# A change to a kernel

A Trainium2 kernel in Tile for eight cores. Each change is traced through the code before it is run; then its result is given, and at the end why.

## The inputs

From the reference program:

~~~python
kernel_name = 'mk_recurrent_d2_jaxref_r8_0e2e03'
~~~

The reference program's inputs, by name, type and shape, before any split over the cores:

~~~text
L0_attn_x: bfloat16 [32, 256, 128]
L0_attn_Wg_w: bfloat16 [128, 128]
L0_attn_Wg_b: bfloat16 [128]
L0_attn_Wr_w: bfloat16 [128, 128]
L0_attn_Wr_b: bfloat16 [128]
L0_attn_Wk_w: bfloat16 [128, 128]
L0_attn_Wk_b: bfloat16 [128]
L0_attn_Wv_w: bfloat16 [128, 128]
L0_attn_Wv_b: bfloat16 [128]
L0_attn_Wo_w: bfloat16 [128, 128]
L0_attn_Wo_b: bfloat16 [128]
L0_attn_mg: bfloat16 [128]
L0_attn_mr: bfloat16 [128]
L0_attn_mk: bfloat16 [128]
L0_attn_mv: bfloat16 [128]
L0_attn_w: bfloat16 [16, 8]
L0_attn_u: bfloat16 [16, 8]
L0_ffn_W1: bfloat16 [8, 128, 512]
L0_ffn_b1: bfloat16 [8, 512]
L0_ffn_W2: bfloat16 [8, 512, 128]
L0_ffn_b2: bfloat16 [8, 128]
L1_attn_Wqkv: bfloat16 [384, 128]
L1_attn_Wproj: bfloat16 [128, 128]
L1_attn_bproj: bfloat16 [128]
L1_ffn_gate_w: bfloat16 [8, 128]
L1_ffn_gate_b: bfloat16 [8]
L1_ffn_w1: bfloat16 [8, 128, 128]
L1_ffn_b1: bfloat16 [8, 128]
L1_ffn_w2: bfloat16 [8, 128, 128]
L1_ffn_b2: bfloat16 [8, 128]
L1_ffn_w3: bfloat16 [8, 128, 128]
L1_ffn_b3: bfloat16 [8, 128]
~~~

## The kernel

This version passes the check below.

~~~python
import ml_dtypes
import numpy as np
from contextlib import ExitStack
import concourse.bass as bass
from concourse import mybir
A = mybir.AluOpType
F = mybir.ActivationFunctionType
X = mybir.AxisListType.X
BF = mybir.dt.bfloat16
F16 = mybir.dt.float16
F32 = mybir.dt.float32
FR = mybir.dt.float32r
I32 = mybir.dt.int32
E = 8
CHUNKS = [(0, 0, 2, 4), (1, 0, 1, 2), (1, 1, 1, 2)]
ACT_H2 = (1, 5)
DVE_RELU = [{(e, 3) for e in range(E)} | {(e, 1) for e in range(4, E)}] + [{(e, k) for e in range(E) for k in (1, 3)}] * 2
def input_shard_spec():
    return {"L0_attn_x": (("core_a", "core_b", "hbm"), None, None)}
def _consts32():
    ident = np.eye(128, dtype=np.float32)
    blk = np.kron(np.eye(16), np.ones((8, 8))).astype(np.float32) / 8.0
    z = np.zeros((128, 112), np.float32)
    z[np.arange(128), 48 + np.arange(128) // 8] = 1.0 / 8.0
    sel_t = np.zeros((128, 4, 128), np.float32)
    for q in range(4):
        sel_t[16 * q + np.arange(128) // 8, q, np.arange(128)] = 1.0
    iota = np.tile(np.arange(8, dtype=np.float32), (128, 8))
    sel = np.tile((np.eye(8, dtype=np.float32) - 0.5).reshape(1, 64), (128, 1))
    return ident, np.concatenate([ident - blk, z, sel_t.reshape(128, 512), iota, 8 - iota, sel], axis=1)
def _consts16():
    sel = np.repeat(np.eye(8), 128, axis=1)
    return sel.astype(np.float16)
def kernel(tc, ins, outs):
    nc = tc.nc
    v, s, g, t, sy = nc.vector, nc.scalar, nc.gpsimd, nc.tensor, nc.sync
    eye, rest = _consts32()
    c_eye = nc.inline_tensor(eye, name="identity")
    c32 = nc.inline_tensor(rest, name="consts_f32")
    c16 = nc.inline_tensor(_consts16(), name="consts_f16")
    with ExitStack() as ctx:
        sb = ctx.enter_context(tc.sbuf_pool(name="sb", bufs=1))
        ck = ctx.enter_context(tc.sbuf_pool(name="ck", bufs=2))
        wk = ctx.enter_context(tc.sbuf_pool(name="wk", bufs=2))
        hp = ctx.enter_context(tc.sbuf_pool(name="hp", bufs=9))
        dr = ctx.enter_context(tc.tile_pool(name="dr", bufs=2, space=bass.MemoryType.DRAM))
        psh = ctx.enter_context(tc.psum_pool(name="psh", bufs=3))
        psy = ctx.enter_context(tc.psum_pool(name="psy", bufs=1))
        psm = ctx.enter_context(tc.psum_pool(name="psm", bufs=2))
        psa = ctx.enter_context(tc.psum_pool(name="psa", bufs=2))
        def pm(name="m"):
            return psm.tile([128, 512], F32, name=name, tag="m")
        def pa(name="a"):
            return psa.tile([128, 512], F32, name=name, tag="a")
        def ph(name="h"):
            return psh.tile([128, 512], F32, name=name, tag="h")
        def py(name):
            return psy.tile([128, 512], F32, name=name, tag="y")
        dq = [sy, s]
        xall = sb.tile([128, 2, 4, 128], BF, name="xall")
        x2 = ins["L0_attn_x"][:, :, :].rearrange("b n d -> (b n) d")
        sy.dma_start(out=xall[:, 0], in_=x2[0:512, :].rearrange("(p i) d -> p i d", i=4))
        sy.dma_start(out=xall[:, 1].rearrange("p (b i) d -> p b i d", b=2), in_=x2[512:1024, :].rearrange("(b p i) d -> p b i d", b=2, i=2))
        xs_ = [xall[:, 0], xall[:, 1]]
        xch = [xall[:, 0], xall[:, 1, 0:2], xall[:, 1, 2:4]]
        def tok(ap, c):
            if c == 0:
                return ap.rearrange("f (p i) -> f i p", i=4)
            return ap.rearrange("f (b p i) -> f b i p", b=2, i=2)
        def tokt(ap, c, i):
            return tok(ap, c)[:, i, :] if c == 0 else tok(ap, c)[:, i // 2, i % 2, :]
        identf = sb.tile([128, 128], F32, name="identf")
        s.dma_start(out=identf[:], in_=c_eye[:, :])
        identf = identf[:]
        W1 = sb.tile([128, E, 512], FR, name="W1")
        rows = sb.tile([32, 128], BF, name="rows")
        rowsrc = ["L0_attn_mk", "L0_attn_mv", "L0_attn_mr", "L0_attn_mg", "L0_attn_Wk_b", "L0_attn_Wv_b", "L0_attn_Wr_b", "L0_attn_Wg_b", "L0_attn_Wo_b", "L1_attn_bproj"]
        def load_w1(e):
            g.dma_start(out=W1[:, e:e + 2, :], in_=ins["L0_ffn_W1"][e:e + 2, :, :].rearrange("e d f -> d e f"))
        def load_row(n, q):
            q.dma_start(out=rows[n:n + 1, :], in_=ins[rowsrc[n]][:].unsqueeze(0))
        wnat = sb.tile([128, 6, 128], BF, name="wnat")
        wsrc = ["L0_attn_Wk_w", "L0_attn_Wv_w", "L0_attn_Wr_w", "L0_attn_Wg_w", "L0_attn_Wo_w", "L1_attn_Wproj"]
        for n in range(4):
            sy.dma_start(out=wnat[:, n, :], in_=ins[wsrc[n]][:, :])
        for n in range(8):
            load_row(n, g)
        sy.dma_start(out=rows[10:11, :], in_=ins["L0_attn_w"][:, :].rearrange("h d -> (h d)").unsqueeze(0))
        sy.dma_start(out=rows[11:12, :], in_=ins["L0_attn_u"][:, :].rearrange("h d -> (h d)").unsqueeze(0))
        load_w1(0)
        sy.dma_start(out=rows[12:20, :], in_=ins["L1_ffn_b1"][:, :])
        sy.dma_start(out=rows[20:28, :], in_=ins["L1_ffn_b2"][:, :])
        load_row(8, sy)
        load_row(9, sy)
        NR = 28
        b1n = sb.tile([8, 512], BF, name="b1n")
        sy.dma_start(out=b1n[:], in_=ins["L0_ffn_b1"][:, :])
        k16 = sb.tile([8, 8, 128], F16, name="k16")
        sy.dma_start(out=k16[:], in_=c16[:, :].rearrange("e (f p) -> e f p", f=8))
        k32 = sb.tile([128, 944], FR, name="k32")
        s.dma_start(out=k32[:, 752:944].bitcast(F32), in_=c32[:, 752:944])
        s.dma_start(out=k32[:, 0:752].bitcast(F32), in_=c32[:, 0:752])
        center = k32[:, 0:128]
        zsel = k32[:, 128:240]
        selT = k32[0:64, 240:752].rearrange("p (q f) -> p q f", q=4)
        iota8 = k32[:, 752:816].bitcast(F32).rearrange("p (a e) -> p a e", e=8)
        riota = k32[:, 816:848].bitcast(F32).rearrange("p (a e) -> p a e", e=8)
        halfsel = k32[:, 880:944].bitcast(F32).rearrange("p (a e) -> p a e", e=8)
        load_w1(2)
        W2 = sb.tile([128, E, 4, 128], BF, name="W2")
        for e in range(0, E, 4):
            sy.dma_start(out=W2[:, e:e + 4, :, :], in_=ins["L0_ffn_W2"][e:e + 4, :, :].rearrange("e (p c) d -> p e c d", c=4))
        load_w1(4)
        load_w1(6)
        for n in range(4, 6):
            sy.dma_start(out=wnat[:, n, :], in_=ins[wsrc[n]][:, :])
        b2r = sb.tile([8, 128], BF, name="b2r")
        sy.dma_start(out=b2r[:], in_=ins["L0_ffn_b2"][:, :])
        b3r = sb.tile([8, 128], BF, name="b3r")
        sy.dma_start(out=b3r[:], in_=ins["L1_ffn_b3"][:, :])
        gwn = sb.tile([8, 128], BF, name="gwn")
        sy.dma_start(out=gwn[:], in_=ins["L1_ffn_gate_w"][:, :])
        gb = sb.tile([1, 8], FR, name="gb")
        wqkvn = sb.tile([128, 3, 128], BF, name="wqkvn")
        sy.dma_start(out=wqkvn[:], in_=ins["L1_attn_Wqkv"][:, :].rearrange("(a p) m -> p a m", p=128))
        w1r = sb.tile([128, E, 128], FR, name="w1r")
        ew = sb.tile([128, 2, E, 128], BF, name="ew")
        ones32 = sb.tile([1, 128], F32, name="ones32")
        v.memset(ones32[:], 1.0)
        warm = sb.tile([128, 512], BF, name="warm")
        v.memset(warm[:], 0.0)
        for n in range(18):
            p = ph("warm")
            t.matmul(p[:], lhsT=warm[:, 0:128], rhs=warm[:], start=True, stop=True)
        kid = sb.tile([128, 256], BF, name="kid")
        s.activation(out=kid[:, 0:128], in_=identf, func=F.Copy)
        s.activation(out=kid[:, 128:256], in_=identf, func=F.Copy, scale=-1.0)
        ident, nident = kid[:, 0:128], kid[:, 128:256]
        ones1 = sb.tile([1, 128], FR, name="ones1")
        v.tensor_copy(out=ones1[:], in_=ones32[:])
        dec = sb.tile([128, 512], F32, name="dec")
        g.memset(dec[:], 1.0)
        g.memset(dec[:].rearrange("p (b n) -> p b n", b=2)[:, :, 0], 0.0)
        def rsqrt(out, var, n, eps, tag):
            P = var.shape[0]
            ve = wk.tile([P, n], F32, name="ve", tag=tag + "ve")
            v.tensor_scalar(out=ve[:], in0=var, scalar1=float(eps), scalar2=None, op0=A.add)
            sh = wk.tile([P, n], I32, name="sh", tag=tag + "sh")
            v.tensor_scalar(out=sh[:], in0=ve[:].bitcast(I32), scalar1=1, scalar2=None, op0=A.logical_shift_right)
            y = wk.tile([P, n], F32, name="y", tag=tag + "y")
            v.tensor_scalar(out=y[:].bitcast(I32), in0=sh[:], scalar1=-1.0, scalar2=float(0x5F1FFFF9), op0=A.mult, op1=A.add)
            a = wk.tile([P, n], F32, name="a", tag=tag + "a")
            K = 0.703952253
            v.tensor_tensor(out=a[:], in0=y[:], in1=y[:], op=A.mult)
            v.scalar_tensor_tensor(out=a[:], in0=a[:], scalar=-1.0, in1=ve[:], op0=A.mult, op1=A.mult)
            v.scalar_tensor_tensor(out=y[:], in0=a[:], scalar=2.38924456, in1=y[:], op0=A.add, op1=A.mult)
            v.tensor_tensor(out=a[:], in0=y[:], in1=y[:], op=A.mult)
            v.scalar_tensor_tensor(out=a[:], in0=a[:], scalar=-0.5 * K ** 3, in1=ve[:], op0=A.mult, op1=A.mult)
            v.scalar_tensor_tensor(out=out, in0=a[:], scalar=1.5 * K, in1=y[:], op0=A.add, op1=A.mult)
        def stats(xins, tag):
            n = sum(x.shape[1] for x in xins)
            st = wk.tile([128, n, 6], F32, name="st", tag=tag + "st")
            mv = wk.tile([128, n, 2], F32, name="mv", tag=tag + "mv")
            for i in range(n):
                v.bn_stats(st[:, i, :], xins[i // 4][:, i % 4, :])
            for i in range(n):
                v.bn_aggr(mv[:, i, :], st[:, i, :])
            rs = wk.tile([128, n], F32, name="rs", tag=tag + "rs")
            rsqrt(rs[:], mv[:, :, 1], n, 1e-5, tag)
            return mv, rs
        def normalise(xin, dst, mv, rs, tag):
            ni = xin.shape[1]
            nm = wk.tile([128, ni], F32, name="nm", tag=tag + "nm")
            v.scalar_tensor_tensor(out=nm[:], in0=mv[:, :, 0], scalar=-1.0, in1=rs, op0=A.mult, op1=A.mult)
            for i in range(ni):
                if i % 2:
                    s.activation(out=dst[:, i, :], in_=xin[:, i, :], func=F.Identity, scale=rs[:, i:i + 1], bias=nm[:, i:i + 1])
                else:
                    v.tensor_scalar(out=dst[:, i, :], in0=xin[:, i, :], scalar1=mv[:, i, 0:1], scalar2=rs[:, i:i + 1], op0=A.subtract, op1=A.mult)
        mv0, rs0 = stats(xs_, "l0")
        xTs, mTs, mBs = [], [], []
        hv, ha, hr, ht = (wk.tile([128, 8], F32, name=n) for n in ("hv", "ha", "hr", "ht"))
        for c in range(2):
            v.tensor_tensor(out=hv[:, 4 * c:4 * c + 4], in0=xs_[c][:, :, 0], in1=xs_[c][:, :, 1], op=A.add)
        v.scalar_tensor_tensor(out=hv[:], in0=mv0[:, :, 0], scalar=-2.0, in1=hv[:], op0=A.mult, op1=A.add)
        v.tensor_tensor(out=hv[:], in0=hv[:], in1=rs0[:], op=A.mult)
        v.scalar_tensor_tensor(out=ha[:], in0=hv[:], scalar=-1.0, in1=hv[:], op0=A.mult, op1=A.max)
        v.tensor_scalar(out=hr[:], in0=ha[:], scalar1=8388608.0, scalar2=8388608.0, op0=A.add, op1=A.subtract)
        v.tensor_tensor(out=ht[:], in0=hr[:], in1=ha[:], op=A.is_gt)
        v.tensor_tensor(out=hr[:], in0=hr[:], in1=ht[:], op=A.subtract)
        v.tensor_scalar(out=ht[:], in0=hv[:], scalar1=0.0, scalar2=2.0, op0=A.is_ge, op1=A.mult)
        v.scalar_tensor_tensor(out=hr[:], in0=ht[:], scalar=-1.0, in1=hr[:], op0=A.add, op1=A.mult)
        v.tensor_scalar(out=ht[:], in0=hr[:], scalar1=3.5, scalar2=0.125, op0=A.subtract, op1=A.mult)
        v.tensor_scalar(out=ht[:], in0=ht[:], scalar1=12582912.0, scalar2=12582912.0, op0=A.add, op1=A.subtract)
        v.scalar_tensor_tensor(out=hr[:], in0=ht[:], scalar=-8.0, in1=hr[:], op0=A.mult, op1=A.add)
        oh = wk.tile([128, 8, 8], F32, name="oh")
        v.tensor_tensor(out=oh[:], in0=hr[:].unsqueeze(2).broadcast_to([128, 8, 8]), in1=iota8, op=A.is_equal)
        m0 = wk.tile([128, 8, 8], BF, name="m0")
        v.tensor_tensor(out=m0[:, :, 1:8], in0=oh[:, :, 1:8], in1=oh[:, :, 0:7], op=A.add)
        v.tensor_tensor(out=m0[:, :, 0:1], in0=oh[:, :, 0:1], in1=oh[:, :, 7:8], op=A.add)
        for c in range(2):
            xn = ck.tile([128, 4, 128], F32, name="xn")
            normalise(xs_[c], xn, mv0[:, 4 * c:4 * c + 4, :], rs0[:, 4 * c:4 * c + 4], "l0")
            xT = ck.tile([128, 2, 258], FR, name="xT")
            p = pa("xTp")
            for i in range(4):
                t.transpose(tokt(p[:], c, i), xn[:, i, :], identf)
            s.activation(out=xT[:, 0, 1:257], in_=p[:, 0:256], func=F.Copy)
            v.tensor_copy(out=xT[:, 1, 1:257], in_=p[:, 256:512])
            v.tensor_copy(out=xT[:, :, 0:1], in_=xT[:, :, 256:257])
            xTs.append(xT)
        rT = sb.tile([128, 32], F32, name="rT")
        p = psy.tile([128, 1024], BF, name="tr1", tag="y")
        t.transpose(p[:, 0:NR], rows[0:NR, :], ident[0:NR, 0:NR])
        for c in range(4):
            t.transpose(p[:, 32 + 8 * c:40 + 8 * c], b1n[:].rearrange("e (f c) -> e c f", c=4)[:, c, :], ident[0:8, 0:8])
        v.tensor_copy(out=rT[:, 0:NR], in_=p[:, 0:NR])
        b1T = sb.tile([128, 4, 8], F32, name="b1T")
        v.tensor_copy(out=b1T[:], in_=p[:, 32:64].rearrange("p (c e) -> p c e", c=4))
        rb1 = sb.tile([128, 4, 8], F16, name="rb1")
        v.tensor_scalar(out=rb1[:], in0=b1T[:], scalar1=0.0, scalar2=None, op0=A.max)
        bsel = sb.tile([128, 4, E, E], F16, name="bsel")
        for c in range(4):
            v.tensor_tensor(out=bsel[:, c], in0=rb1[:, c, :].unsqueeze(2).broadcast_to([128, E, E]), in1=halfsel, op=A.mult)
        nb2T = sb.tile([128, 8], F32, name="nb2T")
        v.tensor_scalar(out=nb2T[:], in0=rT[:, 20:28], scalar1=-1.0, scalar2=None, op0=A.mult)
        omm = sb.tile([128, 4], F32, name="omm")
        v.tensor_scalar(out=omm[:], in0=rT[:, 0:4], scalar1=-1.0, scalar2=1.0, op0=A.mult, op1=A.add)
        decc = sb.tile([128, 2], F32, name="decc")
        s.activation(out=decc[:, 0:1], in_=rT[:, 10:11], func=F.Exp)
        s.activation(out=decc[:, 1:2], in_=decc[:, 0:1], func=F.Exp, scale=-1.0)
        v.tensor_scalar(out=dec[:], in0=dec[:], scalar1=decc[:, 1:2], scalar2=None, op0=A.mult)
        bsc = sb.tile([128, 3], F32, name="bsc")
        v.tensor_scalar(out=bsc[:, 0:1], in0=rT[:, 7:8], scalar1=0.5, scalar2=None, op0=A.mult)
        v.tensor_scalar(out=bsc[:, 1:2], in0=rT[:, 8:9], scalar1=0.25, scalar2=None, op0=A.mult)
        v.tensor_scalar(out=bsc[:, 2:3], in0=rT[:, 9:10], scalar1=0.5, scalar2=None, op0=A.mult)
        p = psh.tile([128, 1024], BF, name="tr2", tag="h")
        for n in range(4):
            t.transpose(p[:, n * 128:(n + 1) * 128], wnat[:, n, :], ident)
        wmix = sb.tile([128, 4, 2, 128], FR, name="wmix")
        for n in range(4):
            s.activation(out=wmix[:, n, 0, :], in_=p[:, n * 128:(n + 1) * 128], func=F.Copy, scale=rT[:, n:n + 1])
            s.activation(out=wmix[:, n, 1, :], in_=p[:, n * 128:(n + 1) * 128], func=F.Copy, scale=omm[:, n:n + 1])
        woT = sb.tile([128, 128], FR, name="woT")
        wpT = sb.tile([128, 128], BF, name="wpT")
        bsel2 = sb.tile([128, E, E], BF, name="bsel2")
        g.memset(bsel2[:], 0.0)
        for e in range(8):
            if e not in ACT_H2:
                g.tensor_copy(out=bsel2[:, e, e:e + 1], in_=rT[:, 20 + e:21 + e])
        for c in range(2):
            p = pm("mTp")
            for i in range(4):
                t.matmul(tokt(p[0:8, 0:512], c, i), lhsT=m0[:, 4 * c + i, :], rhs=ident, start=True, stop=True)
            mT = ck.tile([8, 512], F16, name="mT")
            v.tensor_copy(out=mT[:], in_=p[0:8, 0:512])
            mB = ck.tile([128, E, 512], F16, name="mB", tag="bB", bufs=3)
            if c == 0:
                for e in range(E):
                    p = ph("mBp")
                    t.matmul(p[:], lhsT=k16[:, e, :], rhs=mT[:], start=True, stop=True)
                    if e % 4 == 3:
                        v.tensor_copy(out=mB[:, e, :], in_=p[:])
                    else:
                        s.activation(out=mB[:, e, :], in_=p[:], func=F.Copy)
            else:
                md = dr.tile([8, 512], F16, name="md")
                sy.dma_start(out=md[:], in_=mT[:])
                for q in range(2):
                    sy.dma_start(out=mB[:, 4 * q:4 * q + 4, :], in_=md[4 * q:4 * q + 4, :].rearrange("e n -> (e n)").unsqueeze(0).broadcast_to([128, 2048]).rearrange("p (e n) -> p e n", e=4))
            mTs.append(mT)
            mBs.append(mB)
        def proj(n, c):
            ps = (pa if n % 2 else pm)("proj")
            t.matmul(ps[:], lhsT=wmix[:, n, 0, :], rhs=xTs[c][:, :, 1:257], start=True, stop=False)
            t.matmul(ps[:], lhsT=wmix[:, n, 1, :], rhs=xTs[c][:, :, 0:256], start=False, stop=True)
            return ps
        def attn0(c):
            kp = proj(0, c)
            kf = wk.tile([128, 512], F32, name="kf", tag="f", bufs=10)
            s.activation(out=kf[:], in_=kp[:], func=F.Identity, bias=rT[:, 4:5])
            vp = proj(1, c)
            kv = wk.tile([128, 512], F32, name="kv", tag="f", bufs=10)
            v.scalar_tensor_tensor(out=kv[:], in0=vp[:], scalar=rT[:, 5:6], in1=kf[:], op0=A.add, op1=A.mult)
            acc = wk.tile([128, 512], F32, name="acc", tag="f", bufs=10)
            v.tensor_tensor_scan(out=acc[:], data0=dec[:], data1=kv[:], initial=0.0, op0=A.mult, op1=A.add)
            v.scalar_tensor_tensor(out=acc[:], in0=kv[:], scalar=rT[:, 11:12], in1=acc[:], op0=A.mult, op1=A.add)
            rp = proj(2, c)
            rw = wk.tile([128, 512], FR, name="rw", tag="f", bufs=10)
            v.scalar_tensor_tensor(out=rw[:], in0=rp[:], scalar=rT[:, 6:7], in1=acc[:], op0=A.add, op1=A.mult)
            gp = proj(3, c)
            tg = wk.tile([128, 512], F32, name="tg", tag="f", bufs=10)
            s.activation(out=tg[:], in_=gp[:], func=F.Tanh, bias=bsc[:, 0:1], scale=0.5)
            cp = pm("cp")
            t.matmul(cp[:], lhsT=center, rhs=rw[:], start=True, stop=True)
            sq = wk.tile([128, 512], FR, name="sq", tag="f", bufs=10)
            s.activation(out=sq[:], in_=cp[:], func=F.Square)
            cent = wk.tile([128, 512], F32, name="cent", tag="f", bufs=10)
            v.scalar_tensor_tensor(out=cent[:], in0=tg[:], scalar=1.0, in1=cp[:], op0=A.add, op1=A.mult)
            vp = pa("varp")
            for q in range(4):
                t.matmul(vp[0:64, 0:128], lhsT=zsel[:, 48 - 16 * q:112 - 16 * q], rhs=sq[:, q * 128:(q + 1) * 128], start=q == 0, stop=q == 3)
            rstd = wk.tile([64, 128], FR, name="rstd")
            rsqrt(rstd[:], vp[0:64, 0:128], 128, 1e-5, "gn")
            rp = pm("rsp")
            for q in range(4):
                t.matmul(rp[:, q * 128:(q + 1) * 128], lhsT=selT[:, q, :], rhs=rstd[:], start=True, stop=True)
            o1 = ck.tile([128, 512], FR, name="o1")
            v.tensor_tensor(out=o1[:], in0=cent[:], in1=rp[:], op=A.mult)
            return o1
        def consts0():
            p = pm("ce0p")
            t.matmul(p[0:8, 0:128], lhsT=ident[0:8, 0:8], rhs=b2r[:], start=True, stop=False)
            for e in range(E):
                for k in range(4):
                    t.matmul(p[0:8, 0:128], lhsT=bsel[:, k, e, :], rhs=W2[:, e, k, :], start=False, stop=(e, k) == (E - 1, 3))
            s.activation(out=ce0[:], in_=p[0:8, 0:128], func=F.Copy)
            p = psa.tile([128, 1024], BF, name="tr4", tag="a")
            for n in range(2):
                t.transpose(p[:, n * 128:(n + 1) * 128], wnat[:, 4 + n, :], ident)
            s.activation(out=woT[:], in_=p[:, 0:128], func=F.Copy, scale=0.125)
            s.activation(out=wpT[:], in_=p[:, 128:256], func=F.Copy, scale=0.5)
        ce0 = sb.tile([8, 128], F16, name="ce0")
        def gated(yp, sp, bias, tscale, base, dst, ni):
            n = ni * 128
            th = wk.tile([128, 512], F32, name="th", tag="f", bufs=10)
            s.activation(out=th[:, 0:n], in_=yp[:, 0:n], func=F.Tanh, scale=tscale)
            u = wk.tile([128, 512], F32, name="u", tag="f", bufs=10)
            v.scalar_tensor_tensor(out=u[:, 0:n], in0=th[:, 0:n], scalar=1.0, in1=yp[:, 0:n], op0=A.add, op1=A.mult)
            G = wk.tile([128, 512], F32, name="G", tag="f", bufs=10)
            v.scalar_tensor_tensor(out=G[:, 0:n], in0=sp[:, 0:n], scalar=bias, in1=u[:, 0:n], op0=A.add, op1=A.mult)
            p = pm("Gp")
            for i in range(ni):
                src = G[:, 0:n].rearrange("f (p i) -> f i p", i=ni)[:, i, :]
                t.transpose(p[:, i * 128:(i + 1) * 128], src, identf)
            v.tensor_tensor(out=dst.rearrange("p i d -> p (i d)"), in0=p[:, 0:n], in1=base.rearrange("p i d -> p (i d)"), op=A.add)
        def moe0(m, o1):
            c, b0, nb, ni = CHUNKS[m]
            n, lo = nb * 256, b0 * 256
            yp = py("y0")
            for e in range(E):
                xm = hp.tile([128, 512], FR, name="xm", bufs=4)
                (v if m == 0 and e in (0, 2) else g).tensor_tensor(out=xm[:, 0:n].rearrange("p (b n) -> p b n", b=nb), in0=xTs[c][:, b0:b0 + nb, 1:257].bitcast(F32), in1=mBs[c][:, e, lo:lo + n].rearrange("p (b n) -> p b n", b=nb), op=A.mult)
                for k in range(4):
                    hps = ph("h0")
                    t.matmul(hps[:, 0:n], lhsT=W1[:, e, :].rearrange("d (f k) -> d k f", k=4)[:, k, :], rhs=xm[:, 0:n], start=True, stop=True)
                    hh = hp.tile([128, 512], F16, name="hh")
                    if (e, k) in DVE_RELU[m]:
                        v.tensor_scalar(out=hh[:, 0:n], in0=hps[:, 0:n], scalar1=b1T[:, k, e:e + 1], scalar2=0.0, op0=A.add, op1=A.max)
                    else:
                        s.activation(out=hh[:, 0:n], in_=hps[:, 0:n], func=F.Relu, bias=b1T[:, k, e:e + 1])
                    t.matmul(yp[:, 0:n], lhsT=W2[:, e, k, :], rhs=hh[:, 0:n], start=(e, k) == (0, 0), stop=False)
                if m == 0 and e == 4:
                    consts0()
            t.matmul(yp[:, 0:n], lhsT=ce0[:], rhs=mTs[c][:, lo:lo + n], start=False, stop=True)
            sp = pm("s0")
            t.matmul(sp[:, 0:n], lhsT=woT[:], rhs=o1[:, lo:lo + n], start=True, stop=True)
            x1 = ck.tile([128, ni, 128], F32, name="x1", tag="x1%d" % ni, bufs=1 if ni == 4 else 2)
            gated(yp, sp, bsc[:, 1:2], 0.25, xch[m], x1[:, 0:ni], ni)
            return x1[:, 0:ni]
        wq = sb.tile([128, 384], FR, name="wq")
        gwT = sb.tile([128, 8], FR, name="gwT")
        ce1 = sb.tile([8, 128], F16, name="ce1")
        for n, nm in enumerate(["L1_ffn_w2", "L1_ffn_w3"]):
            sy.dma_start(out=ew[:, n, :, :], in_=ins[nm][:, :, :].rearrange("e d o -> d e o"))
        def weights1():
            p = psm.tile([128, 1024], BF, name="tr3", tag="m")
            for a in range(3):
                t.transpose(p[:, a * 128:(a + 1) * 128], wqkvn[:, a, :], ident)
            t.transpose(p[:, 384:392], gwn[:], ident[0:8, 0:8])
            pq = p[:, 0:384].rearrange("p (h c) -> p h c", c=24)
            s.activation(out=wq[:, 0:128].rearrange("p (h d) -> p h d", h=16), in_=pq[:, :, 0:8], func=F.Copy)
            s.activation(out=wq[:, 128:256].rearrange("p (h d) -> p h d", h=16), in_=pq[:, :, 8:16], func=F.Copy)
            s.activation(out=wq[:, 256:384].rearrange("p (d h) -> p h d", h=16), in_=pq[:, :, 16:24], func=F.Copy)
            s.activation(out=gwT[:], in_=p[:, 384:392], func=F.Copy)
            p = pm("ce1p")
            t.matmul(p[0:8, 0:128], lhsT=ident[0:8, 0:8], rhs=b3r[:], start=True, stop=False)
            for e in range(E):
                t.matmul(p[0:8, 0:128], lhsT=bsel2[:, e, :], rhs=ew[:, 1, e, :], start=False, stop=e == E - 1)
            s.activation(out=ce1[:], in_=p[0:8, 0:128], func=F.Copy)
        def bc(ap, w=8):
            return ap.unsqueeze(2).broadcast_to([128, ap.shape[1], w])
        def small(name, *shape):
            return wk.tile([128, *shape], F32, name=name, tag="%s%d" % (name, shape[0]))
        def top(src, tag, ni):
            ri = riota[:, 0:ni]
            mx = small(tag + "mx", ni)
            v.tensor_reduce(out=mx[:], in_=src[:], axis=X, op=A.max)
            eq = small(tag + "eq", ni, 8)
            v.tensor_tensor(out=eq[:], in0=src[:], in1=bc(mx[:]), op=A.is_equal)
            v.tensor_tensor(out=eq[:], in0=eq[:], in1=ri, op=A.mult)
            ix = small(tag + "ix", ni)
            v.tensor_reduce(out=ix[:], in_=eq[:], axis=X, op=A.max)
            oh_ = small(tag + "oh", ni, 8)
            v.tensor_tensor(out=oh_[:], in0=ri, in1=bc(ix[:]), op=A.is_equal)
            return mx, oh_
        def norm_gate(m, x1):
            ni = CHUNKS[m][3]
            n = ni * 128
            x1n = ck.tile([128, ni, 128], F32, name="x1n", tag="x1n%d" % ni, bufs=1 if ni == 4 else 2)
            mv, rs = stats([x1], "l1%d" % ni)
            normalise(x1, x1n, mv, rs[:], "l1%d" % ni)
            p = pm("hTp")
            for i in range(ni):
                t.transpose(p[:, 0:n].rearrange("f (p i) -> f i p", i=ni)[:, i, :], x1n[:, i, :], identf)
            hT = ck.tile([128, n], FR, name="hT", tag="hT%d" % ni, bufs=1 if ni == 4 else 2)
            s.activation(out=hT[:, 0:n], in_=p[:, 0:n], func=F.Copy)
            gp = pm("gatep")
            for i in range(ni):
                o = gp[:, i * 8:(i + 1) * 8]
                t.matmul(o, lhsT=tile_of(hT, ni, i), rhs=gwT[:], start=True, stop=False)
                t.matmul(o, lhsT=ones1[:], rhs=gb[:], start=False, stop=True)
            lg = small("lg", ni, 8)
            v.tensor_copy(out=lg[:], in_=gp[:, 0:8 * ni].rearrange("p (a b) -> p a b", b=8))
            mx1, oh1 = top(lg, "t1", ni)
            lg2 = small("lg2", ni, 8)
            v.scalar_tensor_tensor(out=lg2[:], in0=oh1[:], scalar=-1e30, in1=lg[:], op0=A.mult, op1=A.add)
            _, oh2 = top(lg2, "t2", ni)
            ex = small("ex", ni, 8)
            v.tensor_tensor(out=ex[:], in0=lg[:], in1=bc(mx1[:]), op=A.subtract)
            s.activation(out=ex[:], in_=ex[:], func=F.Exp)
            sm = small("sm_", ni)
            v.tensor_reduce(out=sm[:], in_=ex[:], axis=X, op=A.add)
            v.reciprocal(sm[:], sm[:])
            v.tensor_tensor(out=ex[:, :, 0:2], in0=ex[:, :, 0:2], in1=bc(sm[:], 2), op=A.mult)
            cw = small("cw", ni, 8)
            v.tensor_tensor(out=cw[:], in0=oh1[:], in1=ex[:, :, 0:1].broadcast_to([128, ni, 8]), op=A.mult)
            v.tensor_tensor(out=oh2[:], in0=oh2[:], in1=ex[:, :, 1:2].broadcast_to([128, ni, 8]), op=A.mult)
            cwb = wk.tile([128, 4, 8], BF, name="cwb")
            v.tensor_tensor(out=cwb[:, 0:ni], in0=cw[:], in1=oh2[:], op=A.add)
            p = pm("cwTp")
            for i in range(ni):
                t.matmul(p[0:8, 0:n].rearrange("e (p i) -> e i p", i=ni)[:, i, :], lhsT=cwb[:, i, :], rhs=ident, start=True, stop=True)
            cwT = ck.tile([8, n], F16, name="cwT", tag="cwT%d" % ni, bufs=1 if ni == 4 else 2)
            s.activation(out=cwT[:, 0:n], in_=p[0:8, 0:n], func=F.Copy)
            cd = dr.tile([8, 512], F16, name="cd")
            sy.dma_start(out=cd[:, 0:n], in_=cwT[:, 0:n])
            cB = ck.tile([128, E, 512], F16, name="cB", tag="bB", bufs=3)
            for q in range(2):
                sy.dma_start(out=cB[:, 4 * q:4 * q + 4, 0:n], in_=cd[4 * q:4 * q + 4, 0:n].unsqueeze(0).broadcast_to([128, 4, n]))
            return hT, cwT, cB
        def tile_of(a, ni, i):
            return a[:, 0:ni * 128].rearrange("f (p i) -> f i p", i=ni)[:, i, :]
        def attn1(m, hT):
            ni = CHUNKS[m][3]
            attT = ck.tile([128, ni * 128], F16, name="attT", tag="attT%d" % ni, bufs=1 if ni == 4 else 2)
            qs, prs = [None] * 4, [None] * 4
            first = (3, 0, 2, 1) if ni == 4 else (1, 0)
            for i in first:
                bank = pa("qkvp")
                t.matmul(bank[:, 0:384], lhsT=tile_of(hT, ni, i), rhs=wq[:], start=True, stop=True)
                q0 = wk.tile([128, 384], F16, name="qkv", bufs=4)
                s.activation(out=q0[:], in_=bank[:, 0:384], func=F.Copy)
                qs[i] = q0
            def scores(i):
                pr = wk.tile([128, 16, 16, 8], BF, name="pr", tag="prod", bufs=6)
                q3 = qs[i][:, 0:128].rearrange("p (h d) -> p h d", h=16).unsqueeze(2).broadcast_to([128, 16, 16, 8])
                k3 = qs[i][:, 128:256].rearrange("p (h d) -> p h d", h=16).unsqueeze(1).broadcast_to([128, 16, 16, 8])
                (g if i >= 2 else v).tensor_tensor(out=pr[:], in0=q3, in1=k3, op=A.mult)
                prs[i] = pr
            for i in first:
                scores(i)
            for i in (0, 3, 1, 2) if ni == 4 else (0, 1):
                bank = pa("at")
                q0, pr = qs[i], prs[i]
                sc = bank[:, 0:256]
                prr = pr[:].rearrange("p h g d -> p (h g) d")
                for d in range(8):
                    t.matmul(sc, lhsT=ident, rhs=prr[:, :, d], start=d == 0, stop=d == 7)
                mx = wk.tile([128, 16], BF, name="amx")
                sc3 = sc.rearrange("p (h g) -> p h g", g=16)
                v.tensor_reduce(out=mx[:], in_=sc3, axis=X, op=A.max)
                t.matmul(sc3, lhsT=nident, rhs=mx[:].unsqueeze(2).broadcast_to([128, 16, 16]), start=False, stop=True, skip_group_check=True)
                ee = wk.tile([128, 16, 16], F16, name="ee")
                s.activation(out=ee[:], in_=sc3, func=F.Exp, scale=0.125)
                den = bank[:, 384:400]
                for gg in range(16):
                    t.matmul(den, lhsT=ident, rhs=ee[:, :, gg], start=gg == 0, stop=gg == 15)
                rd = wk.tile([128, 16], F32, name="rd")
                v.reciprocal(rd[:], den)
                pv = wk.tile([128, 16, 8, 16], F16, name="pv", tag="prod", bufs=6)
                a3 = ee[:].unsqueeze(2).broadcast_to([128, 16, 8, 16])
                v3 = q0[:, 256:384].rearrange("p (d g) -> p d g", d=8).unsqueeze(1).broadcast_to([128, 16, 8, 16])
                v.tensor_tensor(out=pv[:], in0=a3, in1=v3, op=A.mult)
                pvr = pv[:].rearrange("p h d g -> p (h d) g")
                av = bank[:, 256:384]
                for gg in range(16):
                    t.matmul(av, lhsT=ident, rhs=pvr[:, :, gg], start=gg == 0, stop=gg == 15)
                att = wk.tile([128, 128], BF, name="att")
                v.tensor_tensor(out=att[:].rearrange("p (h d) -> p h d", d=8), in0=av.rearrange("p (h d) -> p h d", d=8), in1=rd[:].unsqueeze(2).broadcast_to([128, 16, 8]), op=A.mult)
                tp = bank[:, 0:128]
                t.matmul(tp, lhsT=att[:], rhs=ident, start=True, stop=True)
                s.activation(out=tile_of(attT, ni, i), in_=tp, func=F.Copy)
            return attT
        def moe1(m, x1, hT, cwT, cB, attT):
            ni = CHUNKS[m][3]
            n = ni * 128
            yp = py("y1")
            for e in range(E):
                hps = ph("h1")
                t.matmul(hps[:, 0:n], lhsT=w1r[:, e, :], rhs=hT[:, 0:n], start=True, stop=True)
                h1 = hp.tile([128, 512], BF, name="h1", tag="hh")
                s.activation(out=h1[:, 0:n], in_=hps[:, 0:n], func=F.Relu, bias=rT[:, 12 + e:13 + e])
                hps = ph("h2")
                t.matmul(hps[:, 0:n], lhsT=ew[:, 0, e, :], rhs=h1[:, 0:n], start=True, stop=True)
                h2 = hp.tile([128, 512], F16, name="h2", tag="hh")
                if e not in ACT_H2:
                    v.scalar_tensor_tensor(out=h2[:, 0:n], in0=hps[:, 0:n], scalar=nb2T[:, e:e + 1], in1=cB[:, e, 0:n], op0=A.max, op1=A.mult)
                else:
                    hr_ = hp.tile([128, 512], F16, name="hr_", tag="hh")
                    s.activation(out=hr_[:, 0:n], in_=hps[:, 0:n], func=F.Relu, bias=rT[:, 20 + e:21 + e])
                    v.tensor_tensor(out=h2[:, 0:n], in0=hr_[:, 0:n], in1=cB[:, e, 0:n], op=A.mult)
                t.matmul(yp[:, 0:n], lhsT=ew[:, 1, e, :], rhs=h2[:, 0:n], start=e == 0, stop=False)
            t.matmul(yp[:, 0:n], lhsT=ce1[:], rhs=cwT[:, 0:n], start=False, stop=True)
            sp = pm("s1")
            t.matmul(sp[:, 0:n], lhsT=wpT[:], rhs=attT[:, 0:n], start=True, stop=True)
            fin = ck.tile([128, ni, 128], BF, name="fin", tag="fin%d" % ni, bufs=1 if ni == 4 else 2)
            gated(yp, sp, bsc[:, 2:3], 0.5, x1, fin[:, 0:ni], ni)
            return fin[:, 0:ni]
        every = sb.tile([128, 8, 1024], BF, name="every")
        M = len(CHUNKS)
        x1, hg, at = [None] * M, [None] * M, [None] * M
        o1 = [attn0(0), attn0(1)]
        x1[0] = moe0(0, o1[0])
        g.dma_start(out=gb[:], in_=ins["L1_ffn_gate_b"][:].unsqueeze(0))
        g.dma_start(out=w1r[:], in_=ins["L1_ffn_w1"][:, :, :].rearrange("e d o -> d e o"))
        weights1()
        hg[0] = norm_gate(0, x1[0])
        at[0] = attn1(0, hg[0][0])
        for m in range(1, M):
            x1[m] = moe0(m, o1[1])
            hg[m] = norm_gate(m, x1[m])
            at[m] = attn1(m, hg[m][0])
        base = [0]
        for ch in CHUNKS:
            base.append(base[-1] + 128 * ch[3])
        with tc.collective(replica_groups=[list(range(8))], shared_outs=[every[:]], sems=M) as cc:
            for m in range(M):
                fin = moe1(m, x1[m], *hg[m], at[m])
                cc.remote_dma_broadcast_einops(every[:, :, base[m]:base[m + 1]], fin.rearrange("p i d -> p (i d)"), remote_sem=cc.sems[m], repeat="R p f -> S p R f")
            for m in range(M):
                lo, hi, ni = base[m], base[m + 1], CHUNKS[m][3]
                cc.wait_inc(cc.sems[m], 16, acquire=[every[:, :, lo:hi]])
                dst = outs[0][:, :, :].rearrange("(r b) n d -> r (b n) d", r=8)[:, lo:hi, :].rearrange("r (p i) d -> p r (i d)", i=ni)
                for q in range(2):
                    dq[q].dma_start(out=dst[:, 4 * q:4 * q + 4], in_=every[:, 4 * q:4 * q + 4, lo:hi])
~~~

## The check

Each version is built for the chip and then run in the instruction-level simulator with its race detector on. The run must end, and the outputs must be finite and agree with the reference within bounds. A version can fail by a data race, a semaphore race, a deadlock, NaN or inf, wrong values, a read of memory that it has not written, or a refusal by the build. The simulator fills memory that was never written with NaN and refuses most reads of bytes that still belong to an earlier tile. Tile gives a tile its slot at its first write; tiles of one tag take their slots in the order in which the code first writes them, while other ready work may be reordered; a deadlock over slots is found when the kernel is built.

## Change 1, to the kernel above

~~~diff
--- before.py
+++ after.py
@@ -12,9 +12,9 @@
 FR = mybir.dt.float32r
 I32 = mybir.dt.int32
 E = 8
-CHUNKS = [(0, 0, 2, 4), (1, 0, 1, 2), (1, 1, 1, 2)]
+CHUNKS = [(0, 0, 2, 4), (1, 0, 2, 4)]
 ACT_H2 = (1, 5)
-DVE_RELU = [{(e, 3) for e in range(E)} | {(e, 1) for e in range(4, E)}] + [{(e, k) for e in range(E) for k in (1, 3)}] * 2
+DVE_RELU = [{(e, 3) for e in range(E)} | {(e, 1) for e in range(4, E)}, {(e, 3) for e in range(E)} | {(e, 1) for e in range(1, E, 2)}]
 def input_shard_spec():
     return {"L0_attn_x": (("core_a", "core_b", "hbm"), None, None)}
 def _consts32():
@@ -59,16 +59,11 @@
         dq = [sy, s]
         xall = sb.tile([128, 2, 4, 128], BF, name="xall")
         x2 = ins["L0_attn_x"][:, :, :].rearrange("b n d -> (b n) d")
-        sy.dma_start(out=xall[:, 0], in_=x2[0:512, :].rearrange("(p i) d -> p i d", i=4))
-        sy.dma_start(out=xall[:, 1].rearrange("p (b i) d -> p b i d", b=2), in_=x2[512:1024, :].rearrange("(b p i) d -> p b i d", b=2, i=2))
+        sy.dma_start(out=xall[:], in_=ins["L0_attn_x"][:, :, :].rearrange("(c b) n d -> c (b n) d", c=2).rearrange("c (p i) d -> p c i d", i=4))
         xs_ = [xall[:, 0], xall[:, 1]]
-        xch = [xall[:, 0], xall[:, 1, 0:2], xall[:, 1, 2:4]]
-        def tok(ap, c):
-            if c == 0:
-                return ap.rearrange("f (p i) -> f i p", i=4)
-            return ap.rearrange("f (b p i) -> f b i p", b=2, i=2)
+        xch = xs_
         def tokt(ap, c, i):
-            return tok(ap, c)[:, i, :] if c == 0 else tok(ap, c)[:, i // 2, i % 2, :]
+            return ap.rearrange("f (p i) -> f i p", i=4)[:, i, :]
         identf = sb.tile([128, 128], F32, name="identf")
         s.dma_start(out=identf[:], in_=c_eye[:, :])
         identf = identf[:]
@@ -179,6 +174,24 @@
                     v.tensor_scalar(out=dst[:, i, :], in0=xin[:, i, :], scalar1=mv[:, i, 0:1], scalar2=rs[:, i:i + 1], op0=A.subtract, op1=A.mult)
         mv0, rs0 = stats(xs_, "l0")
         xTs, mTs, mBs = [], [], []
+        rT = sb.tile([128, 32], F32, name="rT")
+        p = psy.tile([128, 1024], BF, name="tr1", tag="y")
+        t.transpose(p[:, 0:NR], rows[0:NR, :], ident[0:NR, 0:NR])
+        v.tensor_copy(out=rT[:, 0:NR], in_=p[:, 0:NR])
+        omm = sb.tile([128, 4], F32, name="omm")
+        v.tensor_scalar(out=omm[:], in0=rT[:, 0:4], scalar1=-1.0, scalar2=1.0, op0=A.mult, op1=A.add)
+        decc = sb.tile([128, 2], F32, name="decc")
+        s.activation(out=decc[:, 0:1], in_=rT[:, 10:11], func=F.Exp)
+        s.activation(out=decc[:, 1:2], in_=decc[:, 0:1], func=F.Exp, scale=-1.0)
+        p = psh.tile([128, 1024], BF, name="tr2", tag="h")
+        for n in range(4):
+            t.transpose(p[:, n * 128:(n + 1) * 128], wnat[:, n, :], ident)
+        wmix = sb.tile([128, 4, 2, 128], FR, name="wmix")
+        for n in range(4):
+            s.activation(out=wmix[:, n, 0, :], in_=p[:, n * 128:(n + 1) * 128], func=F.Copy, scale=rT[:, n:n + 1])
+            s.activation(out=wmix[:, n, 1, :], in_=p[:, n * 128:(n + 1) * 128], func=F.Copy, scale=omm[:, n:n + 1])
+        woT = sb.tile([128, 128], FR, name="woT")
+        wpT = sb.tile([128, 128], BF, name="wpT")
         hv, ha, hr, ht = (wk.tile([128, 8], F32, name=n) for n in ("hv", "ha", "hr", "ht"))
         for c in range(2):
             v.tensor_tensor(out=hv[:, 4 * c:4 * c + 4], in0=xs_[c][:, :, 0], in1=xs_[c][:, :, 1], op=A.add)
@@ -209,51 +222,15 @@
             v.tensor_copy(out=xT[:, 1, 1:257], in_=p[:, 256:512])
             v.tensor_copy(out=xT[:, :, 0:1], in_=xT[:, :, 256:257])
             xTs.append(xT)
-        rT = sb.tile([128, 32], F32, name="rT")
-        p = psy.tile([128, 1024], BF, name="tr1", tag="y")
-        t.transpose(p[:, 0:NR], rows[0:NR, :], ident[0:NR, 0:NR])
-        for c in range(4):
-            t.transpose(p[:, 32 + 8 * c:40 + 8 * c], b1n[:].rearrange("e (f c) -> e c f", c=4)[:, c, :], ident[0:8, 0:8])
-        v.tensor_copy(out=rT[:, 0:NR], in_=p[:, 0:NR])
-        b1T = sb.tile([128, 4, 8], F32, name="b1T")
-        v.tensor_copy(out=b1T[:], in_=p[:, 32:64].rearrange("p (c e) -> p c e", c=4))
-        rb1 = sb.tile([128, 4, 8], F16, name="rb1")
-        v.tensor_scalar(out=rb1[:], in0=b1T[:], scalar1=0.0, scalar2=None, op0=A.max)
-        bsel = sb.tile([128, 4, E, E], F16, name="bsel")
-        for c in range(4):
-            v.tensor_tensor(out=bsel[:, c], in0=rb1[:, c, :].unsqueeze(2).broadcast_to([128, E, E]), in1=halfsel, op=A.mult)
-        nb2T = sb.tile([128, 8], F32, name="nb2T")
-        v.tensor_scalar(out=nb2T[:], in0=rT[:, 20:28], scalar1=-1.0, scalar2=None, op0=A.mult)
-        omm = sb.tile([128, 4], F32, name="omm")
-        v.tensor_scalar(out=omm[:], in0=rT[:, 0:4], scalar1=-1.0, scalar2=1.0, op0=A.mult, op1=A.add)
-        decc = sb.tile([128, 2], F32, name="decc")
-        s.activation(out=decc[:, 0:1], in_=rT[:, 10:11], func=F.Exp)
-        s.activation(out=decc[:, 1:2], in_=decc[:, 0:1], func=F.Exp, scale=-1.0)
-        v.tensor_scalar(out=dec[:], in0=dec[:], scalar1=decc[:, 1:2], scalar2=None, op0=A.mult)
-        bsc = sb.tile([128, 3], F32, name="bsc")
-        v.tensor_scalar(out=bsc[:, 0:1], in0=rT[:, 7:8], scalar1=0.5, scalar2=None, op0=A.mult)
-        v.tensor_scalar(out=bsc[:, 1:2], in0=rT[:, 8:9], scalar1=0.25, scalar2=None, op0=A.mult)
-        v.tensor_scalar(out=bsc[:, 2:3], in0=rT[:, 9:10], scalar1=0.5, scalar2=None, op0=A.mult)
-        p = psh.tile([128, 1024], BF, name="tr2", tag="h")
-        for n in range(4):
-            t.transpose(p[:, n * 128:(n + 1) * 128], wnat[:, n, :], ident)
-        wmix = sb.tile([128, 4, 2, 128], FR, name="wmix")
-        for n in range(4):
-            s.activation(out=wmix[:, n, 0, :], in_=p[:, n * 128:(n + 1) * 128], func=F.Copy, scale=rT[:, n:n + 1])
-            s.activation(out=wmix[:, n, 1, :], in_=p[:, n * 128:(n + 1) * 128], func=F.Copy, scale=omm[:, n:n + 1])
-        woT = sb.tile([128, 128], FR, name="woT")
-        wpT = sb.tile([128, 128], BF, name="wpT")
-        bsel2 = sb.tile([128, E, E], BF, name="bsel2")
-        g.memset(bsel2[:], 0.0)
-        for e in range(8):
-            if e not in ACT_H2:
-                g.tensor_copy(out=bsel2[:, e, e:e + 1], in_=rT[:, 20 + e:21 + e])
+            for n in range(5 if c == 0 else 0):
+                p = ph("warm2")
+                t.matmul(p[:], lhsT=center, rhs=xT[:, :, 1:257], start=True, stop=True)
         for c in range(2):
             p = pm("mTp")
             for i in range(4):
                 t.matmul(tokt(p[0:8, 0:512], c, i), lhsT=m0[:, 4 * c + i, :], rhs=ident, start=True, stop=True)
             mT = ck.tile([8, 512], F16, name="mT")
-            v.tensor_copy(out=mT[:], in_=p[0:8, 0:512])
+            s.activation(out=mT[:], in_=p[0:8, 0:512], func=F.Copy)
             mB = ck.tile([128, E, 512], F16, name="mB", tag="bB", bufs=3)
             if c == 0:
                 for e in range(E):
@@ -270,6 +247,28 @@
                     sy.dma_start(out=mB[:, 4 * q:4 * q + 4, :], in_=md[4 * q:4 * q + 4, :].rearrange("e n -> (e n)").unsqueeze(0).broadcast_to([128, 2048]).rearrange("p (e n) -> p e n", e=4))
             mTs.append(mT)
             mBs.append(mB)
+        pb = psy.tile([128, 1024], BF, name="tr5", tag="y")
+        for c in range(4):
+            t.transpose(pb[:, 32 + 8 * c:40 + 8 * c], b1n[:].rearrange("e (f c) -> e c f", c=4)[:, c, :], ident[0:8, 0:8])
+        b1T = sb.tile([128, 4, 8], F32, name="b1T")
+        v.tensor_copy(out=b1T[:], in_=pb[:, 32:64].rearrange("p (c e) -> p c e", c=4))
+        rb1 = sb.tile([128, 4, 8], F16, name="rb1")
+        v.tensor_scalar(out=rb1[:], in0=b1T[:], scalar1=0.0, scalar2=None, op0=A.max)
+        bsel = sb.tile([128, 4, E, E], F16, name="bsel")
+        for c in range(4):
+            v.tensor_tensor(out=bsel[:, c], in0=rb1[:, c, :].unsqueeze(2).broadcast_to([128, E, E]), in1=halfsel, op=A.mult)
+        nb2T = sb.tile([128, 8], F32, name="nb2T")
+        v.tensor_scalar(out=nb2T[:], in0=rT[:, 20:28], scalar1=-1.0, scalar2=None, op0=A.mult)
+        v.tensor_scalar(out=dec[:], in0=dec[:], scalar1=decc[:, 1:2], scalar2=None, op0=A.mult)
+        bsc = sb.tile([128, 3], F32, name="bsc")
+        v.tensor_scalar(out=bsc[:, 0:1], in0=rT[:, 7:8], scalar1=0.5, scalar2=None, op0=A.mult)
+        v.tensor_scalar(out=bsc[:, 1:2], in0=rT[:, 8:9], scalar1=0.25, scalar2=None, op0=A.mult)
+        v.tensor_scalar(out=bsc[:, 2:3], in0=rT[:, 9:10], scalar1=0.5, scalar2=None, op0=A.mult)
+        bsel2 = sb.tile([128, E, E], BF, name="bsel2")
+        g.memset(bsel2[:], 0.0)
+        for e in range(8):
+            if e not in ACT_H2:
+                g.tensor_copy(out=bsel2[:, e, e:e + 1], in_=rT[:, 20 + e:21 + e])
         def proj(n, c):
             ps = (pa if n % 2 else pm)("proj")
             t.matmul(ps[:], lhsT=wmix[:, n, 0, :], rhs=xTs[c][:, :, 1:257], start=True, stop=False)
@@ -501,7 +500,7 @@
                 t.matmul(hps[:, 0:n], lhsT=w1r[:, e, :], rhs=hT[:, 0:n], start=True, stop=True)
                 h1 = hp.tile([128, 512], BF, name="h1", tag="hh")
                 s.activation(out=h1[:, 0:n], in_=hps[:, 0:n], func=F.Relu, bias=rT[:, 12 + e:13 + e])
-                hps = ph("h2")
+                hps = pa("h2") if m == len(CHUNKS) - 1 else ph("h2")
                 t.matmul(hps[:, 0:n], lhsT=ew[:, 0, e, :], rhs=h1[:, 0:n], start=True, stop=True)
                 h2 = hp.tile([128, 512], F16, name="h2", tag="hh")
                 if e not in ACT_H2:
~~~

### Trace

1. The hunks, in diff order.
 - `CHUNKS` goes from three entries to two, both with `nb=2, ni=4`. `DVE_RELU` becomes a two-entry list.
 - The two `xall` loads become one. `xch = xs_`, `tok` disappears, and `tokt` always uses `i=4`.
 - `rT`, `omm`, `decc`, `tr2`, `wmix`, `woT`, `wpT` move up to just after `stats`. This touches PSUM tags "y" and "h".
 - Five `warm2` matmuls on tag "h" are added after xT of c = 0.
 - The `mT` copy moves from VectorE to ScalarE.
 - The b1 transposes move to a new tile `tr5` (tag "y"), followed by `b1T`, `rb1`, `bsel`, `nb2T`, `dec`, `bsc`, `bsel2`.
 - In the last `moe1`, `h2` uses tag "a" in place of tag "h".

2. Input load. The shape implied by the old code is 1024 rows of 128. `"(c b) n d -> c (b n) d"` with c=2 gives [2, 512, 128], and `"c (p i) d -> p c i d"` with i=4 gives [128, 2, 4, 128]. That equals the shape of `xall[:]`. Dim 0 on the SBUF side is the partition and the later dims stay inside the row. For c=1 the row is 512+4p+i. Does the output agree? `base` becomes [0, 512, 1024], and in the store `lo:hi` = 512:1024 with `"r (p i) d -> p r (i d)", i=4` gives the same row. The layout is consistent.

3. Token order in the transposes. `tokt` for c=1 now yields columns 4p+i, so the column is the local token. In `xTp`, columns 0:256 are batch 2 of the core and 256:512 are batch 3. The old layout also put a token at its own column, so the shift in `proj` and the reset of `dec` at n=0 hold. `gated` and `tile_of` read with `i=ni=4`, which matches the new chunk. `m0[:, 4*c+i]` uses the same (p, i). This closes.

4. Moved reads. `rT` needs `rows[0:28]`: rows 0..7 by `load_row(n, g)`, 8 and 9 by `load_row(.., sy)`, 10, 11, and 12..27 by `sy.dma_start`. All precede the transpose. `ident` is written by the `kid` activations before `stats`. `wnat[:, 0:4]` is loaded early. `omm` reads `rT[:, 0:4]` after its copy. `decc` is written before `dec` is scaled by it, and `attn0` reads `dec` later. `halfsel` is in k32 columns 880:944, loaded by the 752:944 DMA. All are written in time.

5. `tr5`. The tile is [128, 1024] BF, 2048 bytes, one bank. Columns 32..63 are written by four transposes of width 8, even counts starting on 4-byte boundaries, so the paired-word write named in the Trainium skill's "PSUM — Partial Sum Buffer" lands each element in place. `b1T` reads exactly 32:64. Tag "y" has one slot: tr1 (last read by the `rT` copy), tr5, then `y0`. Each is released by an earlier reader, so no cycle arises there.

6. `warm2`. lhsT `center` is [128,128] FR and rhs `xT[:, :, 1:257]` is [128, 2, 256], hence 512 output columns, one bank. Columns 1:257 are written by the ScalarE and VectorE copies just above. The result has no reader, like the existing `warm` tiles. `s.activation(out=mT[:], in_=p[0:8, 0:512])` is ScalarE reading PSUM and writing fp16 in SBUF, which is legal.

7. `h2` on tag "a". For m=1 the eight `h2` tiles share the two slots of `psa`. Each is read by one VectorE or ScalarE instruction before the next reuse. Earlier "a" tiles, `qkvp` and `at` of `attn1(1)`, are finished by their copies. Nothing holds those slots.

8. `CHUNKS` and the slots of `ck`. The tile in `moe0` is `x1 = ck.tile([128, ni, 128], F32, name="x1", tag="x1%d" % ni, bufs=1 if ni == 4 else 2)`. Before the change, m=0 used tag x14 with one slot and one tile, and m=1, 2 used tag x12 with two slots and two tiles. After it, m=0 and m=1 both use tag x14 with one slot. Does the second tile have to wait for something later than itself?
 - `x1[0]` is read by `norm_gate(0, x1[0])`, and again by `moe1(m, x1[m], ...)` for m=0, where `gated(yp, sp, bsc[:, 2:3], 0.5, x1, ...)` uses it as `base` in the final add.
 - That `moe1(0)` stands in the collective block, after `x1[m] = moe0(m, o1[1])` for m=1.
 - So the write of `x1[1]`, the final `v.tensor_tensor(out=dst...)` of `moe0(1)`, needs the slot that is freed only by the final add of `moe1(0)`.

9. Could reordering run `moe1(0)` ahead of the write of `x1[1]`? Tag "m" of `psm` has two slots and a fixed order of first writes.
 - From there on, the code writes "m" tiles as `s0`(1), `Gp`(1), `hTp`(1), `gatep`(1), `cwTp`(1), `s1`(0), `Gp`(0).
 - `hTp`(1) is first written by `t.transpose(..., x1n[:, i, :], identf)`. `x1n` comes from `normalise(x1, x1n, ...)` reading `x1[1]`.
 - `s1`(0) is first written by `t.matmul(sp[:, 0:n], lhsT=wpT[:], rhs=attT...)` and must come after `hTp`(1).
 - The final add of `moe1(0)` reads `Gp`(0), made from `G`, which reads `sp` = `s1`(0).
 The circle is: `x1[1]` write → waits for the last read of `x1[0]` → needs `Gp`(0) → needs `s1`(0) → behind `hTp`(1) → needs `x1n[1]` → needs `x1[1]`. Nothing in the printed lines breaks it.

10. The other single-slot tags show the same pattern. `hT` (tag hT4) of m=0 is read by the w1 matmuls of `moe1(0)`; `hT[1]` is written in `norm_gate(1)`. Tag cwT4 is held until the `ce1` matmul of `moe1(0)`. Tag attT4 is held until `s1`(0) is computed, which reads `attT` of m=0. `x1n` is read only inside `norm_gate`, so x1n4 is freed in time, and `fin4` is reused only after the broadcast of m=0. The x1 cycle alone suffices.

11. `bB` with three slots: mB0, mB1, cB0, cB1. cB1 takes the slot of mB0, whose readers are all in `moe0(0)`. That is free. Dropping the ni=2 tags shrinks SBUF use, so space is not the issue. `sems=M` is 2, indexed by m = 0, 1, with one broadcast and one wait each; consistent.

12. Weighing. Layout, moved reads, PSUM tiles and collective indices close. The slot cycle of steps 8 and 9 holds on every schedule, because it rests on data dependencies and on the fixed order within tag "m". It is found while the kernel is built, before any value is computed. The forecast is a deadlock over the single slot of tag x14, with hT4, cwT4 and attT4 as further holders.

Verdict before the run: it deadlocks (chance of passing: 3 in 100).

### Result

The version deadlocked.

~~~text
concourse.bass_interp.DeadlockException: Deadlock detected!
Tile x1_1300 (needed by I-1312, InstTensorTensor from kernel.py::335) is waiting for a slot of tag 'x14' of pool 'ck' (bufs=1); all of that tag's slots are held by x1_751.
If the tiles on a line above must be live at the same time, raise bufs= for their tag or give some of them another tag.
Core 0, ins I-1316, InstBNStats from kernel.py::160 deadlocked waiting for instruction I-1312, InstTensorTensor from kernel.py::335 to complete in instruction I-1316
Core 0, ins I-1317, InstBNStats from kernel.py::160 deadlocked waiting for instruction I-1312, InstTensorTensor from kernel.py::335 to complete in instruction I-1317
Core 0, ins I-1320, InstBNStatsAggregate from kernel.py::162 deadlocked waiting for instruction I-1316, InstBNStats from kernel.py::160 to complete in instruction I-1320
Core 0, ins I-1321, InstBNStatsAggregate from kernel.py::162 deadlocked waiting for instruction I-1317, InstBNStats from kernel.py::160 to complete in instruction I-1321
Core 0, ins I-1326, InstTensorScalarPtr from kernel.py::142 deadlocked waiting for instruction I-1321, InstBNStatsAggregate from kernel.py::162 to complete in instruction I-1326
Core 0, ins I-1326, InstTensorScalarPtr from concourse/kernel
~~~

## Trying a fix

Steps 8 and 9 found this: x1_1300, written by I-1312, waits for the one slot of 'x14' that x1_751 holds. Step 10's holders hT4, cwT4 and attT4 need a second slot too; fin4, now reused across a broadcast, gets one as well. The message is cut.

~~~diff
--- before.py
+++ after.py
@@ -355,5 +355,5 @@
             sp = pm("s0")
             t.matmul(sp[:, 0:n], lhsT=woT[:], rhs=o1[:, lo:lo + n], start=True, stop=True)
-            x1 = ck.tile([128, ni, 128], F32, name="x1", tag="x1%d" % ni, bufs=1 if ni == 4 else 2)
+            x1 = ck.tile([128, ni, 128], F32, name="x1", tag="x1%d" % ni, bufs=2)
             gated(yp, sp, bsc[:, 1:2], 0.25, xch[m], x1[:, 0:ni], ni)
             return x1[:, 0:ni]
@@ -403,5 +403,5 @@
             for i in range(ni):
                 t.transpose(p[:, 0:n].rearrange("f (p i) -> f i p", i=ni)[:, i, :], x1n[:, i, :], identf)
-            hT = ck.tile([128, n], FR, name="hT", tag="hT%d" % ni, bufs=1 if ni == 4 else 2)
+            hT = ck.tile([128, n], FR, name="hT", tag="hT%d" % ni, bufs=2)
             s.activation(out=hT[:, 0:n], in_=p[:, 0:n], func=F.Copy)
             gp = pm("gatep")
@@ -431,5 +431,5 @@
             for i in range(ni):
                 t.matmul(p[0:8, 0:n].rearrange("e (p i) -> e i p", i=ni)[:, i, :], lhsT=cwb[:, i, :], rhs=ident, start=True, stop=True)
-            cwT = ck.tile([8, n], F16, name="cwT", tag="cwT%d" % ni, bufs=1 if ni == 4 else 2)
+            cwT = ck.tile([8, n], F16, name="cwT", tag="cwT%d" % ni, bufs=2)
             s.activation(out=cwT[:, 0:n], in_=p[0:8, 0:n], func=F.Copy)
             cd = dr.tile([8, 512], F16, name="cd")
@@ -443,5 +443,5 @@
         def attn1(m, hT):
             ni = CHUNKS[m][3]
-            attT = ck.tile([128, ni * 128], F16, name="attT", tag="attT%d" % ni, bufs=1 if ni == 4 else 2)
+            attT = ck.tile([128, ni * 128], F16, name="attT", tag="attT%d" % ni, bufs=2)
             qs, prs = [None] * 4, [None] * 4
             first = (3, 0, 2, 1) if ni == 4 else (1, 0)
@@ -514,5 +514,5 @@
             sp = pm("s1")
             t.matmul(sp[:, 0:n], lhsT=wpT[:], rhs=attT[:, 0:n], start=True, stop=True)
-            fin = ck.tile([128, ni, 128], BF, name="fin", tag="fin%d" % ni, bufs=1 if ni == 4 else 2)
+            fin = ck.tile([128, ni, 128], BF, name="fin", tag="fin%d" % ni, bufs=2)
             gated(yp, sp, bsc[:, 2:3], 0.5, x1, fin[:, 0:ni], ni)
             return fin[:, 0:ni]
~~~

Both chunks' x1, hT, cwT and attT can now be live until the collective block, so no write of these waits for moe1(0). Space does not grow beyond the passing kernel: one full slot plus two half slots there equals two full slots here, and x1n4 keeps one. Tags bB, prod and y turn over within finished stages. The remaining risk is a second fault in the moved setup or the two-semaphore collective that the deadlock hid. Chance of passing: 90 in 100.

The patched version passed the check.

The run confirms that the five `bufs=2` lines together pass the check, though nothing ran on a chip. The patch cures the fault for the check and keeps the merged chunks. That hT4, cwT4 and attT4 "need a second slot too" is unproven: the printed tag orders close no circle for them, and no run tested a line alone. Together with fin4's, those slots cost 5120 bytes per partition.

## Why change 1 failed

The rules that decide are the stated slot rule, by which tiles of one tag are first written in code order, and the code's own expression `bufs=1 if ni == 4 else 2`. Before the change only m=0 used the full-size tag, so its single slot was never asked for twice, and m=1 and 2 had the two slots of x12 between them.

On a chip. The build stops while the instructions are being ordered, so no program exists and nothing reaches a chip.

The trace in hindsight. Steps 8 and 9 decided it and hold, and the message confirms their edge. Step 10, "The other single-slot tags show the same pattern", is unproven, as is the "further holders" of step 12. It lists readers in `moe1(0)` for hT4 and cwT4, but those matmuls write tags "h" and "y", not "m", and `s1`(0), the reader of attT4, needs neither `attT`[1] nor its slot. The printed tag orders therefore close no circle there. Whether the collective block holds those readers back is not printed, and the patched version raised all these tags at once, so it does not isolate them. The failing build stopped before any value was computed. The patched version's pass bears out the result of steps 2 to 7 and 11 as a whole.

To carry over. When loop entries are merged or resized and a tile's tag and `bufs` depend on the size, recount how many tiles of each tag are live together, and follow the held tile's last reader through the first-write order of the other tags it needs.
